# A change to a kernel

A Trainium2 kernel in Tile. Each change is traced through the code before it is run; then its result is given, and at the end why.

## The kernel

This version passes the check below.

~~~python
from collections import defaultdict
from contextlib import ExitStack
import concourse.bass as bass
import concourse.tile as tile
from concourse import mybir
from concourse.masks import make_identity
from concourse._compat import with_exitstack
F32 = mybir.dt.float32
I32 = mybir.dt.int32
AF = mybir.ActivationFunctionType
ALU = mybir.AluOpType
AX = mybir.AxisListType
PSUM = bass.MemoryType.PSUM
DRAM = bass.MemoryType.DRAM
@with_exitstack
def kernel_body(
    ctx: ExitStack,
    tc: tile.TileContext,
    x: bass.AP,
    src: bass.AP,
    mask: bass.AP,
    wqT: bass.AP,
    bq: bass.AP,
    wkT: bass.AP,
    bk: bass.AP,
    wvT: bass.AP,
    bv: bass.AP,
    lut: bass.AP,
    gate_idxT: bass.AP,
    up_idxT: bass.AP,
    down_idxT: bass.AP,
    out: bass.AP,
):
    nc = tc.nc
    P = 128
    B, C, T = x.shape
    HEADS, D = 16, 16
    LUT = lut.shape[0]
    INTER = gate_idxT.shape[1]
    NEG = 1.0e6
    EPS = 1e-5
    QK = 0.25
    NCH = T // P
    NCC = C // P
    NK = B * NCC
    NU = 2 * NK
    NH = T // P
    NO = (INTER + P - 1) // P
    AHEAD = 7
    NSTEP = NCH * NU
    PIECE = INTER // 4
    FIRST = 3
    ctx.enter_context(tc.manual_schedule())
    cpool = ctx.enter_context(tc.tile_pool(name="const", bufs=1))
    wpool = ctx.enter_context(tc.tile_pool(name="ffnw", bufs=1))
    rpool = ctx.enter_context(tc.tile_pool(name="res", bufs=2))
    xpool = ctx.enter_context(tc.tile_pool(name="xT", bufs=3))
    dpool = ctx.enter_context(tc.tile_pool(name="dram", bufs=1, space=DRAM))
    ps_a = ctx.enter_context(tc.tile_pool(name="ps_a", bufs=2, space=PSUM))
    ps_b = ctx.enter_context(tc.tile_pool(name="ps_b", bufs=4, space=PSUM))
    ident = cpool.tile([P, P], F32, tag="ident", name="ident")
    make_identity(nc, ident)
    eps = cpool.tile([P, 1], F32, tag="eps", name="eps")
    nc.vector.memset(eps, EPS)
    lut_b = cpool.tile([P, LUT], F32, tag="lut", name="lut_b")
    lut_x = cpool.tile([P, LUT // 2], I32, tag="lutx", name="lut_x")
    wg = wpool.tile([P, NH, INTER], F32, tag="wg", name="wg")
    wu = wpool.tile([P, NH, INTER], F32, tag="wu", name="wu")
    mcomp = cpool.tile([P, B, 32], F32, tag="mcomp", name="mcomp")
    x2_d = [dpool.tile([P, T], F32, tag=f"x2_{k}", name=f"x2_{k}") for k in range(NK)]
    def row_stats(pool, mv, xt, name):
        st = pool.tile([P, 6], F32, tag="bn", name=f"bn_{name}")
        nc.vector.bn_stats(st, xt)
        nc.vector.bn_aggr(mv, st)
    def row_rstd(mv, rstd, nmr):
        nc.scalar.activation(rstd, mv[:, :, 1], AF.Sqrt, bias=eps)
        nc.vector.reciprocal(rstd, rstd)
        nc.vector.scalar_tensor_tensor(nmr, mv[:, :, 0], -1.0, rstd, ALU.mult, ALU.mult)
    lut_i = lut_b.bitcast(I32)
    def look_up(pool, dst, it, name):
        rows, n = it.shape
        v = nc.vector
        def new(tag):
            return pool.tile([P, n], I32, tag=tag, name=f"{tag}_{name}")[:rows]
        m, ops = [], []
        def low():
            m.append(new("b0"))
            v.tensor_scalar(m[0], it, 31, 31, ALU.logical_shift_left, ALU.arith_shift_right)
        def bit(i):
            m.append(new(f"b{i}"))
            v.tensor_scalar(m[i], it, 1 << i, None, ALU.bitwise_and)
        ops.append(low)
        for i in range(1, 4):
            ops.append(lambda i=i: bit(i))
        d = dst.bitcast(I32)
        got = {}
        def leaf(k, to):
            a, c = lut_x[:rows, k : k + 1], lut_i[:rows, 2 * k : 2 * k + 1]
            v.tensor_scalar(to, m[0], a, c, ALU.bitwise_and, ALU.bitwise_xor)
            got[k] = to
        def join(level, k, k2):
            v.copy_predicated(got[k], m[level], got[k2])
        ops.append(lambda: leaf(0, d))
        ops.append(lambda: leaf(1, new("ta")))
        ops.append(lambda: join(1, 0, 1))
        ops.append(lambda: leaf(2, new("tb")))
        ops.append(lambda: leaf(3, new("ta")))
        ops.append(lambda: join(1, 2, 3))
        ops.append(lambda: join(2, 0, 2))
        ops.append(lambda: leaf(4, new("tb")))
        ops.append(lambda: leaf(5, new("ta")))
        ops.append(lambda: join(1, 4, 5))
        ops.append(lambda: leaf(6, new("tc")))
        ops.append(lambda: leaf(7, new("ta")))
        ops.append(lambda: join(1, 6, 7))
        ops.append(lambda: join(2, 4, 6))
        ops.append(lambda: join(3, 0, 4))
        return ops
    xTs = {}
    mvs = cpool.tile([P, NK, 2], F32, tag="mvs", name="mvs")
    rstds = cpool.tile([P, NK], F32, tag="rstds", name="rstds")
    nmrs = cpool.tile([P, NK], F32, tag="nmrs", name="nmrs")
    x2s, xns = {}, {}
    def load_x2(k):
        x2s[k] = rpool.tile([P, T], F32, tag="x2", name=f"x2t_{k}", bufs=4)
        nc.sync.dma_start(x2s[k], x2_d[k])
        return x2s[k]
    def stats2(k):
        row_stats(rpool, mvs[:, k, :], x2s.pop(k), f"f{k}")
    def rstd2(lo, hi):
        at = slice(4 * lo, 4 * hi)
        row_rstd(mvs[:, at, :], rstds[:, at], nmrs[:, at])
    def norm2(k):
        xns[k] = rpool.tile([P, T], F32, tag="xn2", name=f"xn2_{k}", bufs=2)
        nc.vector.tensor_scalar(
            xns[k], x2s.pop(k), rstds[:, k : k + 1], nmrs[:, k : k + 1], ALU.mult, ALU.add
        )
    def turn2(k):
        n, t = divmod(k, 4)
        if t == 0:
            xTs[n] = xpool.tile([P, NH, 4 * P], F32, tag="xT", name=f"xT_{n}")
        pt = ps_b.tile([P, 512], F32, tag="b", name=f"pt_{k}")
        xn = xns.pop(k)
        for h in range(NH):
            nc.tensor.transpose(pt[:, h * P : (h + 1) * P], xn[:, h * P : (h + 1) * P], ident)
        nc.scalar.copy(xTs[n][:, :, t * P : (t + 1) * P], pt.rearrange("p (h r) -> p h r", r=P))
    with ExitStack() as att:
        ac = att.enter_context(tc.tile_pool(name="att_const", bufs=1))
        p1 = att.enter_context(tc.tile_pool(name="att1", bufs=1))
        p2 = att.enter_context(tc.tile_pool(name="att2", bufs=2))
        pp = att.enter_context(tc.tile_pool(name="att_p", bufs=3))
        lp = att.enter_context(tc.tile_pool(name="lookup", bufs=1))
        wq = ac.tile([P, NCC, C], F32, tag="wq", name="wq")
        wk = ac.tile([P, NCC, C], F32, tag="wk", name="wk")
        wv = ac.tile([P, NCC, C], F32, tag="wv", name="wv")
        bvb = ac.tile([P, C], F32, tag="bvb", name="bvb")
        rows = ac.tile([B * NCH + 2 * NCC, P], F32, tag="rows", name="rows")
        cols = ac.tile([P, B * NCH + 2 * NCC], F32, tag="cols", name="cols")
        bqc = cols[:, B * NCH : B * NCH + NCC]
        bkc = cols[:, B * NCH + NCC : B * NCH + 2 * NCC]
        mrows = ac.tile([P, T], F32, tag="mrows", name="mrows")
        mq16, mk16 = mrows[0:B], mrows[32 : 32 + B]
        ones = mrows[96:104]
        mv1 = ac.tile([P, NK, 2], F32, tag="mv1", name="mv1")
        rstd1 = ac.tile([P, NK], F32, tag="rstd1", name="rstd1")
        nmr1 = ac.tile([P, NK], F32, tag="nmr1", name="nmr1")
        qps = [ac.tile([P, T], F32, tag=f"qp{i}", name=f"qp{i}") for i in range(4)]
        kps = [ac.tile([P, T], F32, tag=f"kp{i}", name=f"kp{i}") for i in range(4)]
        vas = [ac.tile([P, NCH, HEADS, 32], F32, tag=f"va{i}", name=f"va{i}") for i in range(2)]
        qds = [dpool.tile([8, 32, T], F32, tag=f"qd{i}", name=f"qd{i}") for i in range(2)]
        kds = [dpool.tile([8, 32, T], F32, tag=f"kd{i}", name=f"kd{i}") for i in range(2)]
        def times(row, n):
            return row.rearrange("p (o t) -> p o t", o=1).to_broadcast([1, n, T])
        xss = {}
        def load_xs(b):
            for o in range(NCC):
                xss[b, o] = rpool.tile([P, T], F32, tag="x2", name=f"xs_{b}_{o}", bufs=4)
                nc.sync.dma_start(xss[b, o], x[b, o * P : (o + 1) * P, :])
        def stats1(b):
            for o in range(NCC):
                row_stats(p2, mv1[:, b * NCC + o, :], xss.pop((b, o)), f"a{b}_{o}")
        def rstd1_of(lo, hi):
            at = slice(lo * NCC, hi * NCC)
            row_rstd(mv1[:, at, :], rstd1[:, at], nmr1[:, at])
        inp = {}
        def load_b(b):
            xn = p2.tile([P, NCC, T], F32, tag="xn", name=f"xn_{b}")
            nc.sync.dma_start(xn, x[b].rearrange("(o p) t -> p o t", p=P))
            cx = p2.tile([P, NCC, T], F32, tag="ctx", name=f"ctx_{b}")
            nc.sync.dma_start(cx, src[b].rearrange("(o p) t -> p o t", p=P))
            mb = p2.tile([P, T], F32, tag="mb", name=f"mb_{b}")
            nc.sync.dma_start(mb, mask[b, 0].partition_broadcast(P))
            inp[b] = (cx, xn, mb)
        def norm1(b, eng):
            xn = inp[b][1]
            for o in range(NCC):
                i = b * NCC + o
                eng.tensor_scalar(
                    xn[:, o, :], xn[:, o, :], rstd1[:, i : i + 1], nmr1[:, i : i + 1],
                    ALU.mult, ALU.add,
                )
        def set_ones(i):
            t = vas[i].rearrange("p c (h e) d -> p c h e d", e=2)
            for e in range(2):
                nc.gpsimd.memset(t[:, :, :, e, 16 * (1 - e) : 16 * (2 - e)], 1.0)
        cx0 = p2.tile([P, NCC, T], F32, tag="ctx", name="ctx_0")
        xn0 = p2.tile([P, NCC, T], F32, tag="xn", name="xn_0")
        mb0 = p2.tile([P, T], F32, tag="mb", name="mb_0")
        inp[0] = (cx0, xn0, mb0)
        for o in range(NCC):
            nc.sync.dma_start(xn0[:, o, :], x[0, o * P : (o + 1) * P, :])
        nc.scalar.dma_start(wk, wkT.rearrange("(o p) n -> p o n", p=P))
        nc.scalar.dma_start(cx0, src[0].rearrange("(o p) t -> p o t", p=P))
        nc.sync.dma_start(mk16, mask[:, 0, :])
        nc.sync.dma_start(mb0, mask[0, 0].partition_broadcast(P))
        w0 = pp.tile([P, 4, NCC, P], F32, tag="pt", name="w0")
        nc.gpsimd.memset(w0, 0.0)
        nc.gpsimd.memset(ones, 1.0)
        brow = pp.tile([P, P], F32, tag="pt", name="brow")
        nc.vector.memset(brow, 0.0)
        nc.vector.memset(brow[0:64, 16:P:32], NEG / QK)
        for i in range(2):
            nc.vector.memset(brow[64:P, 16 + i : P : 32], 1.0)
        mbk = pp.tile([P, T], F32, tag="pt", name="mbk")
        nc.sync.dma_start(mbk, mask[0, 0].partition_broadcast(P))
        nc.sync.dma_start(wq, wqT.rearrange("(o p) n -> p o n", p=P))
        for i, w in enumerate((bq, bk)):
            for e in range(2):
                at = 64 * i + 32 * e
                nc.gpsimd.dma_start(
                    brow[at : at + 1].rearrange("o (j e d) -> o j e d", e=2, d=D)[:, :, 0],
                    w[0:P].rearrange("(o j e d) -> o j e d", o=1, e=2, d=D)[:, :, e],
                )
        n = B * NCH
        nc.gpsimd.dma_start(rows[0:n], mask.rearrange("b o (c p) -> (b o c) p", p=P))
        for i, w in enumerate((bq, bk)):
            at = n + NCC * i
            nc.gpsimd.dma_start(rows[at : at + NCC], w.rearrange("(o p) -> o p", p=P))
        nc.gpsimd.dma_start(mq16, mask[:, 0, :])
        nc.scalar.dma_start(wv, wvT.rearrange("(o p) n -> p o n", p=P))
        nc.scalar.dma_start(bvb, bv.partition_broadcast(P))
        nc.scalar.dma_start(lut_b, lut.partition_broadcast(P))
        zeros = rpool.tile([P, T], F32, tag="rb", name="zeros", bufs=1)
        nc.gpsimd.memset(zeros, 0.0)
        def fill_rows():
            for i in (1, 0):
                nc.gpsimd.dma_start(kds[i][:, 18:32, :], zeros[0 : 8 * 14])
                nc.gpsimd.dma_start(qds[i][:, 17:32, :], zeros[0 : 8 * 15])
                nc.gpsimd.dma_start(kds[i][:, 17, :], ones)
        def load_mcomp():
            for h in range(8):
                nc.gpsimd.dma_start(
                    mcomp[16 * h : 16 * (h + 1)],
                    mask[:, 0, :].rearrange("b (a f) -> a b f", f=32),
                )
        def pad(i, e):
            w = (wk, wq)[i]
            to = w0[:, 2 * i + e].rearrange("p o (j r) -> p o j r", r=32)[:, :, :, 0:16]
            of = w[:, :, 0:P].rearrange("p o (j e d) -> p o j e d", e=2, d=D)[:, :, :, e]
            if i == 0:
                nc.vector.tensor_copy(to, of)
            else:
                nc.vector.tensor_scalar(to, of, QK, None, ALU.mult)
        def first_tile(which, e):
            i, to, m = (0, kps[e], mbk) if which == "k" else (1, qps[e], mb0)
            ps = ps_b.tile([P, 512], F32, tag="b", name=f"p{which}_first{e}")
            for o in range(NCC):
                nc.tensor.matmul(
                    ps, w0[:, 2 * i + e, o, :], inp[0][i][:, o, :],
                    start=(o == 0), stop=(o == NCC - 1),
                )
            at = 64 * (1 - i) + 32 * e
            nc.vector.scalar_tensor_tensor(to, ps, bcol[:, at : at + 1], m, ALU.add, ALU.mult)
        def warm(n):
            for _ in range(n):
                ps = ps_b.tile([P, 512], F32, tag="b", name="warm")
                nc.tensor.transpose(ps[:, :P], ident, ident)
        warm(60)
        nc.vector.tensor_scalar(mk16, mk16, -1.0, None, ALU.add)
        nc.sync.dma_start(mbk[16:P:32, :], times(mk16[0:1], 4))
        nc.sync.dma_start(mbk[17:P:32, :], ones[0:4])
        for o in range(NCC):
            row_stats(p2, mv1[:, o, :], xn0[:, o, :], f"a0_{o}")
        pad(0, 0)
        rstd1_of(0, 1)
        norm1(0, nc.vector)
        pad(1, 0)
        pc = ps_b.tile([P, 512], F32, tag="b", name="pbrow")
        nc.tensor.transpose(pc[:, :P], brow, ident)
        bcol = pp.tile([P, P], F32, tag="pt", name="bcol")
        nc.vector.tensor_copy(bcol[:, 64:P], pc[:, 64:P])
        nc.vector.tensor_scalar(bcol[:, 0:64], pc[:, 0:64], QK, None, ALU.mult)
        first_tile("k", 0)
        first_tile("q", 0)
        pc = ps_b.tile([P, 512], F32, tag="b", name="pcols")
        n += 2 * NCC
        nc.tensor.transpose(pc[:, :n], rows[:n], ident[:n, :n])
        nc.vector.tensor_copy(cols, pc[:, :n])
        nc.vector.tensor_scalar(bqc, bqc, QK, None, ALU.mult)
        nc.vector.tensor_scalar(mq16, mq16, NEG, None, ALU.mult)
        def lut_diff():
            pairs = lut_i.rearrange("p (k two) -> p two k", two=2)
            nc.vector.tensor_tensor(lut_x, pairs[:, 0], pairs[:, 1], ALU.bitwise_xor)
        nat = {}
        def project(k, which):
            b, oc = divmod(k, NCC)
            cx, xn, mb = inp[b]
            w, src_t = (wk, cx) if which == "k" else (wq, xn)
            ps = ps_b.tile([P, 512], F32, tag="b", name=f"p{which}_{k}")
            for o in range(NCC):
                nc.tensor.matmul(
                    ps, w[:, o, oc * P : (oc + 1) * P], src_t[:, o, :],
                    start=(o == 0), stop=(o == NCC - 1),
                )
            t = p1.tile([P, T], F32, tag=f"nat{which}", name=f"nat{which}_{k}")
            if which == "k":
                nc.scalar.activation(t, ps, AF.Identity, bias=bkc[:, oc : oc + 1])
            else:
                nc.scalar.activation(t, ps, AF.Identity, bias=bqc[:, oc : oc + 1], scale=QK)
            nc.gpsimd.tensor_tensor(t, t, mb, ALU.mult)
            nat[which, k] = t
        def send(k, which):
            b = k // NCC
            d, m16 = (kds, mk16) if which == "k" else (qds, mq16)
            nc.sync.dma_start(d[k % 2][:, 16, :], times(m16[b : b + 1], 8))
            nc.sync.dma_start(d[k % 2][:, 0:16, :], nat.pop((which, k)))
        def fetch(k, e):
            i = 2 * (k % 2) + e
            for d, tiles in ((kds, kps), (qds, qps)):
                nc.sync.dma_start(tiles[i], d[k % 2].rearrange("(j e) r t -> e j r t", e=2)[e])
        def project_v(k, i):
            b, half = divmod(k, 2)
            cx = inp[b][0]
            c = 2 * half + i
            ps = ps_b.tile([P, 512], F32, tag="b", name=f"pv_{b}_{c}")
            for o in range(NCC):
                nc.tensor.matmul(
                    ps[:, :C], cx[:, o, c * P : (c + 1) * P], wv[:, o, :],
                    start=(o == 0), stop=(o == NCC - 1),
                )
            vt = p2.tile([P, C], F32, tag="vt", name=f"vt_{b}_{c}")
            nc.scalar.copy(vt, ps[:, :C])
            nc.gpsimd.tensor_tensor(vt, vt, bvb, ALU.add)
            v4 = vt.rearrange("p (h e d) -> p e h d", e=2, d=D)
            a4 = vas[b % 2][:, c].rearrange("p (h e) d -> p e h d", e=2)
            m = cols[:, b * NCH + c : b * NCH + c + 1]
            for e in range(2):
                nc.gpsimd.tensor_scalar(
                    a4[:, e, :, 16 * e : 16 * e + 16], v4[:, e], m, None, ALU.mult
                )
        nms, pts, us = {}, {}, {}
        def scores(sa, sb):
            ua, ca = divmod(sa, NCH) if sa is not None else (None, None)
            ub, cb = divmod(sb, NCH) if sb is not None else (None, None)
            if ca == 0:
                nms[ua] = p2.tile([P, 4, NCH], F32, tag="nm", name=f"nm_{ua}")
            if sb is not None:
                pts[sb] = pp.tile([P, 4, T], F32, tag="pt", name=f"pt_{ub}_{cb}")
            pairs = []
            for half in range(2):
                pa = None
                pbs = {}
                if sa is not None:
                    pa = ps_a.tile([P, 2, 512], F32, tag="a", name=f"pa_{ua}_{ca}_{half}")
                for jj in range(2):
                    if sa is not None:
                        j = 2 * half + jj
                        at = slice(32 * j, 32 * j + 32)
                        nc.tensor.matmul(
                            pa[:, jj, :], qps[ua % 4][at, ca * P : (ca + 1) * P],
                            kps[ua % 4][at, :], start=True, stop=True,
                        )
                    if sb is not None:
                        j = 2 * (1 - half) + jj
                        at = slice(32 * j, 32 * j + 32)
                        pb = ps_b.tile([P, 512], F32, tag="b", name=f"pb_{ub}_{cb}_{j}")
                        nc.tensor.matmul(
                            pb, kps[ub % 4][at, cb * P : (cb + 1) * P],
                            qps[ub % 4][at, :], start=True, stop=True,
                        )
                        pbs[j] = pb
                pairs.append((half, pa, pbs))
            for half, pa, pbs in pairs:
                if pa is not None:
                    nc.vector.tensor_reduce(
                        nms[ua][:, 2 * half : 2 * half + 2, ca], pa, AX.X, ALU.max, negate=True
                    )
                for j, pb in pbs.items():
                    nc.scalar.activation(pts[sb][:, j, :], pb, AF.Exp)
        def turn_max(u):
            ps = ps_b.tile([P, 512], F32, tag="b", name=f"pmx_{u}")
            nm = nms.pop(u).rearrange("p j c -> p (j c)")
            nc.tensor.transpose(ps[: 4 * NCH, :P], nm, ident)
            mx = p2.tile([4 * NCH, P], F32, tag="mx", name=f"mx_{u}")
            nc.vector.tensor_copy(mx, ps[: 4 * NCH, :P])
            nc.gpsimd.dma_start(qps[u % 4][17 : P : 32, :].rearrange("j (c t) -> j c t", t=P), mx)
        def apply_v(u, half):
            k, e = divmod(u, 2)
            b, oc = divmod(k, NCC)
            ps = ps_b.tile([P, 512], F32, tag="b", name=f"pv_{u}_{half}")
            for i in range(2):
                c = 2 * half + i
                pt = pts.pop(NCH * u + c)
                for j in range(4):
                    nc.tensor.matmul(
                        ps[32 * j : 32 * j + 32, :], vas[b % 2][:, c, 8 * oc + 2 * j + e, :],
                        pt[:, j, :], start=(i == 0), stop=(i == 1),
                    )
            us[u, half] = rpool.tile([P, T], F32, tag=f"us{half}", name=f"us_{u}_{half}", bufs=5 - 4 * half)
            nc.scalar.copy(us[u, half], ps)
        dens, rbs = {}, {}
        def add_halves(u):
            a, b = us[u, 0], us.pop((u, 1))
            nc.gpsimd.tensor_tensor(a, a, b, ALU.add)
        def take_sums(k, e):
            if e == 0:
                dens[k] = rpool.tile([P, 32], F32, tag="den", name=f"den_{k}")
            s = us[2 * k + e, 0][16 * (1 - e) : P : 32, :]
            nc.sync.dma_start(
                dens[k][64 * e : 64 * e + 64, :], s.rearrange("j (a f) -> j a f", f=32)
            )
        def merge(k):
            a, b = us[2 * k, 0], us.pop((2 * k + 1, 0))
            for j in range(4):
                at = slice(32 * j + 16, 32 * j + 32)
                nc.sync.dma_start(a[at, :], b[at, :])
        def invert(k):
            d = dens[k]
            nc.vector.reciprocal(d, d)
            nc.vector.tensor_tensor(d, d, mcomp[:, k // NCC, :], ALU.mult)
        def send_sums(k):
            d = dens.pop(k)
            rd = dpool.tile([8, T], F32, tag=f"rd{k % 2}", name=f"rd_{k}")
            for e in range(2):
                nc.sync.dma_start(
                    rd.rearrange("(j e) t -> e j t", e=2)[e], d[64 * e : 64 * e + 64, :]
                )
            rbs[k] = rd
        def spread_sums(k):
            rb = rpool.tile([P, T], F32, tag="rb", name=f"rb_{k}", bufs=1)
            nc.sync.dma_start(
                rb, rbs[k].rearrange("h (o t) -> h o t", o=1).to_broadcast([8, 16, T])
            )
            b, oc = divmod(k, NCC)
            xr = rpool.tile([P, T], F32, tag="xr", name=f"xr_{k}", bufs=1)
            nc.sync.dma_start(xr, x[b, oc * P : (oc + 1) * P, :])
            rbs[k] = (rb, xr)
        def finish_rows(k):
            rb, xr = rbs.pop(k)
            u = us.pop((2 * k, 0))
            nc.gpsimd.tensor_tensor(rb, u, rb, ALU.mult)
            nc.gpsimd.tensor_tensor(xr, xr, rb, ALU.add)
            nc.sync.dma_start(x2_d[k], xr)
        lumps, after = defaultdict(list), defaultdict(list)
        for u in range(NU):
            lumps[4 * u + 2].append(lambda u=u: apply_v(u, 0))
            lumps[4 * u + 4].append(lambda u=u: apply_v(u, 1))
            after[4 * u + 5].append(lambda u=u: add_halves(u))
        lumps[-7].append(lambda: project(1, "k"))
        lumps[-6].append(lambda: project(1, "q"))
        after[-7].append(lambda: (pad(0, 1), pad(1, 1)))
        lumps[-5].append(lambda: first_tile("k", 1))
        lumps[-4].append(lambda: first_tile("q", 1))
        after[-6].append(lambda: send(1, "k"))
        after[-5].append(lambda: send(1, "q"))
        after[-2].append(lambda: fetch(1, 0))
        lumps[-1].append(lambda: project(2, "k"))
        lumps[0].append(lambda: project(2, "q"))
        after[1] += [lambda: send(2, "k"), lambda: send(2, "q")]
        for k in range(1, NK):
            t = 8 * k
            if k > 2:
                lumps[t - 21].append(lambda k=k: project(k, "q"))
                lumps[t - 17].append(lambda k=k: project(k, "k"))
                after[t - 19].append(lambda k=k: send(k, "q"))
                after[t - 15].append(lambda k=k: send(k, "k"))
            if k > 1:
                after[t - 12].append(lambda k=k: fetch(k, 0))
            after[t - 8].append(lambda k=k: fetch(k, 1))
        for k in range(NK):
            t = 8 * k
            after[t + 7].append(lambda k=k: take_sums(k, 0))
            after[t + 11].append(lambda k=k: (take_sums(k, 1), merge(k)))
            after[t + 13].append(lambda k=k: invert(k))
            after[t + 14].append(lambda k=k: send_sums(k))
            after[t + 17].append(lambda k=k: spread_sums(k))
            after[t + 19].append(lambda k=k: finish_rows(k))
        for u in range(NU):
            lumps[4 * u - 3].append(lambda u=u: turn_max(u))
        lumps[-3].append(lambda: project_v(0, 0))
        lumps[-2] += [lambda: project_v(0, 1), lambda: project_v(1, 0)]
        lumps[-1].append(lambda: project_v(1, 1))
        for k in range(2, NK):
            for i in range(2):
                lumps[8 * k - 15 + 4 * i].append(lambda k=k, i=i: project_v(k, i))
        for b in range(2, B):
            after[16 * b - 31].append(lambda b=b: load_b(b))
            after[16 * b - 25].append(lambda b=b: norm1(b, nc.gpsimd))
        stats_at = {1: -2, 2: 1, 3: 2, 4: 4, 5: 5}
        for b in range(6, B):
            stats_at[b] = 3 * (b - 6) + 9
        for b in range(1, B):
            if b > 2:
                after[stats_at[b] - 3].append(lambda b=b: load_xs(b))
            after[stats_at[b]].append(lambda b=b: stats1(b))
        for lo, hi in ((1, 2), (2, 6), (6, B)):
            after[stats_at[hi - 1]].append(lambda lo=lo, hi=hi: rstd1_of(lo, hi))
        after[-8] += [fill_rows, lambda: (load_xs(1), load_b(1), load_piece(lp, 0))]
        after[-7].append(lambda: set_ones(0))
        after[-4].append(lambda: set_ones(1))
        after[-2].append(lambda: norm1(1, nc.gpsimd))
        after[-2].append(lambda: load_xs(2))
        after[2].append(load_mcomp)
        after[-1].append(lut_diff)
        pieces = [
            (w, idx, h, k)
            for k in range(4)
            for w, idx in ((wg, gate_idxT), (wu, up_idxT))
            for h in range(NH)
        ]
        EARLY = 24
        its = {}
        def load_piece(pool, i):
            w, idx, h, k = pieces[i]
            it = pool.tile([P, PIECE], I32, tag="idx", name=f"idx_{i}", bufs=2)
            nc.sync.dma_start(it, idx[h * P : (h + 1) * P, k * PIECE : (k + 1) * PIECE])
            its[i] = it
        def lookups(pool, lo, hi):
            if lo not in its:
                load_piece(pool, lo)
            for i in range(lo, hi):
                w, idx, h, k = pieces[i]
                ops = look_up(pool, w[:, h, k * PIECE : (k + 1) * PIECE], its.pop(i), f"{i}")
                if i + 1 < hi:
                    load_piece(pool, i + 1)
                for op in ops:
                    op()
                    yield
        early = lookups(lp, 0, EARLY)
        busy = {s for s in stats_at.values()} | {4 * u - 3 for u in range(NU)}
        NT = 4 * FIRST
        turns = NSTEP - 2 * NT
        for i in range(NT):
            after[turns - 5 - 3 * (NT - i)].append(lambda i=i: load_x2(i))
            after[turns - 3 - 3 * (NT - i)].append(lambda i=i: stats2(i))
            busy.add(turns - 3 - 3 * (NT - i))
            after[turns - 3 + 2 * i].append(lambda i=i: load_x2(i))
            after[turns + 2 * i].append(lambda i=i: norm2(i))
            lumps[turns + 1 + 2 * i].append(lambda i=i: turn2(i))
        after[turns - 4].append(lambda: rstd2(0, FIRST))
        for s in range(min(min(after), min(lumps)), NSTEP + 2):
            sa = s + AHEAD if 0 <= s + AHEAD < NSTEP else None
            sb = s if 0 <= s < NSTEP else None
            if sa is not None or sb is not None:
                scores(sa, sb)
            for fn in lumps.pop(s, ()):
                fn()
            for fn in after.pop(s, ()):
                fn()
            if s >= 0:
                n = 0 if s in stats_at.values() else 1 if s in busy else 2
                for _ in range(n + (3 if sa is None else 0)):
                    next(early, None)
        for _ in early:
            pass
        for s in sorted(lumps):
            for fn in lumps[s]:
                fn()
        last = []
        for s in sorted(after):
            last += after[s]
    with ExitStack() as ffn:
        wd_pool = ffn.enter_context(tc.tile_pool(name="wd", bufs=1))
        lp = ffn.enter_context(tc.tile_pool(name="lookup2", bufs=1))
        f1 = ffn.enter_context(tc.tile_pool(name="ffn1", bufs=1))
        wd = wd_pool.tile([P, NO, T], F32, tag="wd", name="wd")
        nblocks = NK // 4
        def rows_of(o):
            return min(P, INTER - o * P)
        def lookups_d():
            for o in range(NO):
                rows = rows_of(o)
                it = lp.tile([P, T], I32, tag="idx", name=f"idx_d{o}", bufs=2)
                nc.sync.dma_start(it[:rows], down_idxT[o * P : o * P + rows, :])
                for op in look_up(lp, wd[:rows, o, :], it[:rows], f"d{o}"):
                    op()
                    yield
        hts = {n: [] for n in range(nblocks)}
        def gate_up(n, o):
            rows = rows_of(o)
            at = slice(o * P, o * P + rows)
            ps = ps_a.tile([P, 2, 512], F32, tag="a", name=f"pgu_{n}_{o}")
            for i, w in enumerate((wg, wu)):
                for h in range(NH):
                    nc.tensor.matmul(
                        ps[:rows, i, :], w[:, h, at], xTs[n][:, h, :],
                        start=(h == 0), stop=(h == NH - 1),
                    )
            sg = rpool.tile([P, 4 * P], F32, tag="us0", name=f"sg_{n}_{o}", bufs=5)
            nc.scalar.activation(sg[:rows], ps[:rows, 0, :], AF.Silu)
            ht = f1.tile([P, 4 * P], F32, tag="ht", name=f"ht_{n}_{o}", bufs=FIRST * NO + 1)
            nc.vector.tensor_tensor(ht[:rows], sg[:rows], ps[:rows, 1, :], ALU.mult)
            hts[n].append((ht, rows))
        def down(n):
            hs = hts.pop(n)
            for t in range(4):
                xr = load_x2(4 * n + t)
                po = ps_b.tile([P, 512], F32, tag="b", name=f"po_{n}_{t}")
                for o, (ht, rows) in enumerate(hs):
                    nc.tensor.matmul(
                        po, ht[:rows, t * P : (t + 1) * P], wd[:rows, o, :],
                        start=(o == 0), stop=(o == NO - 1),
                    )
                ob = rpool.tile([P, T], F32, tag=("rb", "xr")[t % 2], name=f"ob_{n}_{t}", bufs=1)
                nc.vector.tensor_tensor(ob, po, xr, ALU.add)
                b, o = divmod(4 * n + t, NCC)
                nc.sync.dma_start(out[b, o * P : (o + 1) * P, :], ob)
        def preparing(n):
            k = 4 * n
            def at(i):
                if n >= nblocks:
                    return
                if i == 0:
                    for t in range(4):
                        load_x2(k + t)
                elif i == 1:
                    for t in range(4):
                        stats2(k + t)
                    rstd2(n, n + 1)
                    load_x2(k)
                elif i <= 9:
                    t = (i - 2) // 2
                    if i % 2:
                        turn2(k + t)
                    else:
                        norm2(k + t)
                        if t < 3:
                            load_x2(k + t + 1)
            return at
        late = lookups(lp, EARLY, len(pieces))
        late_d = lookups_d()
        def fill(n):
            for _ in range(n):
                if next(late, 1) == 1:
                    next(late_d, None)
        for o in range(NO):
            for n in range(FIRST):
                gate_up(n, o)
                if (o, n) == (0, 0):
                    for fn in last:
                        fn()
                fill(11)
        for _ in late:
            pass
        for _ in late_d:
            pass
        for n in range(FIRST):
            xTs.pop(n)
        prep = preparing(FIRST)
        for n in range(FIRST):
            down(n)
            for i in range(4 * n, 4 * n + 4):
                prep(i)
        for n in range(FIRST, nblocks):
            prep = preparing(n + 1)
            for o in range(NO):
                gate_up(n, o)
                prep(o)
            xTs.pop(n)
            down(n)
_INS = [
    ("x", False),
    ("ctx_2048", False),
    ("mask_Bx1x2048_fk1", False),
    ("L0_xattn_Wq", True),
    ("L0_xattn_bq", False),
    ("L0_xattn_Wk", True),
    ("L0_xattn_bk", False),
    ("L0_xattn_Wv", True),
    ("L0_xattn_bv", False),
    ("L0_ffn_lut", False),
    ("L0_ffn_gate_idx", True),
    ("L0_ffn_up_idx", True),
    ("L0_ffn_down_idx", True),
]
_OUTS = [((16, 256, 512), "float32")]
def kernel(**inputs):
    import numpy as _np
    import concourse.bacc as _bacc
    import concourse.tile as _tile
    from concourse import mybir as _mybir
    from concourse.bass_utils import run_bass_kernel_spmd as _run
    nc = _bacc.Bacc("TRN2", target_bir_lowering=False, num_devices=1)
    arrays, args = {}, []
    for name, turned in _INS:
        a = _np.asarray(inputs[name])
        a = _np.ascontiguousarray(a.T if turned else a)
        arrays[f"in_{name}_dram"] = a
        args.append(
            nc.dram_tensor(
                f"in_{name}_dram", a.shape, _mybir.dt.from_np(a.dtype), kind="ExternalInput"
            ).ap()
        )
    for i, (shape, dtype) in enumerate(_OUTS):
        dt = _mybir.dt.from_np(_np.dtype(dtype))
        args.append(nc.dram_tensor(f"out_{i}_dram", shape, dt, kind="ExternalOutput").ap())
    with _tile.TileContext(nc) as tc:
        kernel_body(tc, *args)
    r = _run(nc, [arrays], core_ids=[0])
    return r.results[0]["out_0_dram"]
~~~

## The check

Each version is built for the chip and then run in the instruction-level simulator with its race detector on. The run must end, and the outputs must be finite and agree with the reference within bounds. A version can fail by a data race, a semaphore race, a deadlock, NaN or inf, wrong values, a read of memory that it has not written, or a refusal by the build. The simulator fills memory that was never written with NaN and refuses most reads of bytes that still belong to an earlier tile. Tile gives a tile its slot at its first write; tiles of one tag take their slots in the order in which the code first writes them, while other ready work may be reordered; a deadlock over slots is found when the kernel is built. The race detector takes semaphore waits and drains, with what follows from them, as order. Queue order serves between TensorE's matmuls and transposes, except in the row-tile case below; on another engine it does not order a compute instruction's write after an earlier compute instruction's read, whatever the distance. It also counts as data races, when nothing orders them, two engines on one PSUM bank and 32-partition quadrant, reads included; two matmuls from different row tiles of one tiling mode into one bank and quadrant; and two Pool instructions in which different Q7 cores both read or both write the same 16 partitions, the cores being counted from each operand's start partition. A wait on an engine's compute instruction covers its earlier compute instructions. Most reads of SBUF or PSUM bytes last written under another tensor's name are refused, padding included.

## Change 1, to the kernel above

~~~diff
--- before.py
+++ after.py
@@ -81,7 +81,7 @@
         rows, n = it.shape
         v = nc.vector
         def new(tag):
-            return pool.tile([P, n], I32, tag=tag, name=f"{tag}_{name}")[:rows]
+            return pool.tile([P, PIECE], I32, tag=tag, name=f"{tag}_{name}")[:rows, :n]
         m, ops = [], []
         def low():
             m.append(new("b0"))
@@ -121,6 +121,7 @@
     rstds = cpool.tile([P, NK], F32, tag="rstds", name="rstds")
     nmrs = cpool.tile([P, NK], F32, tag="nmrs", name="nmrs")
     x2s, xns = {}, {}
+    x3pool = []
     def load_x2(k):
         x2s[k] = rpool.tile([P, T], F32, tag="x2", name=f"x2t_{k}", bufs=4)
         nc.sync.dma_start(x2s[k], x2_d[k])
@@ -138,8 +139,12 @@
     def turn2(k):
         n, t = divmod(k, 4)
         if t == 0:
-            xTs[n] = xpool.tile([P, NH, 4 * P], F32, tag="xT", name=f"xT_{n}")
-        pt = ps_b.tile([P, 512], F32, tag="b", name=f"pt_{k}")
+            pool = xpool if n % 4 < FIRST else x3pool[0]
+            xTs[n] = pool.tile([P, NH, 4 * P], F32, tag="xT", name=f"xT_{n}")
+        if n < FIRST:
+            pt = ps_b.tile([P, 512], F32, tag="b", name=f"pt_{k}")
+        else:
+            pt = ps_a.tile([P, 2, 512], F32, tag="a", name=f"pt_{k}")[:, 0, :]
         xn = xns.pop(k)
         for h in range(NH):
             nc.tensor.transpose(pt[:, h * P : (h + 1) * P], xn[:, h * P : (h + 1) * P], ident)
@@ -504,7 +509,7 @@
                 after[stats_at[b] - 3].append(lambda b=b: load_xs(b))
             after[stats_at[b]].append(lambda b=b: stats1(b))
         for lo, hi in ((1, 2), (2, 6), (6, B)):
-            after[stats_at[hi - 1]].append(lambda lo=lo, hi=hi: rstd1_of(lo, hi))
+            after[stats_at[hi - 1] + (lo > 1)].append(lambda lo=lo, hi=hi: rstd1_of(lo, hi))
         after[-8] += [fill_rows, lambda: (load_xs(1), load_b(1), load_piece(lp, 0))]
         after[-7].append(lambda: set_ones(0))
         after[-4].append(lambda: set_ones(1))
@@ -518,7 +523,7 @@
             for w, idx in ((wg, gate_idxT), (wu, up_idxT))
             for h in range(NH)
         ]
-        EARLY = 24
+        EARLY = 22
         its = {}
         def load_piece(pool, i):
             w, idx, h, k = pieces[i]
@@ -540,14 +545,17 @@
         busy = {s for s in stats_at.values()} | {4 * u - 3 for u in range(NU)}
         NT = 4 * FIRST
         turns = NSTEP - 2 * NT
+        for i in range(16):
+            after[turns - 9 - 3 * (16 - i)].append(lambda i=i: load_x2(i))
+            after[turns - 5 - 3 * (16 - i)].append(lambda i=i: stats2(i))
+            busy.add(turns - 5 - 3 * (16 - i))
         for i in range(NT):
-            after[turns - 5 - 3 * (NT - i)].append(lambda i=i: load_x2(i))
-            after[turns - 3 - 3 * (NT - i)].append(lambda i=i: stats2(i))
-            busy.add(turns - 3 - 3 * (NT - i))
             after[turns - 3 + 2 * i].append(lambda i=i: load_x2(i))
             after[turns + 2 * i].append(lambda i=i: norm2(i))
             lumps[turns + 1 + 2 * i].append(lambda i=i: turn2(i))
-        after[turns - 4].append(lambda: rstd2(0, FIRST))
+        after[turns - 6].append(lambda: rstd2(0, 4))
+        for i in range(2):
+            after[NSTEP - 3 + 2 * i].append(lambda i=i: load_x2(NT + i))
         for s in range(min(min(after), min(lumps)), NSTEP + 2):
             sa = s + AHEAD if 0 <= s + AHEAD < NSTEP else None
             sb = s if 0 <= s < NSTEP else None
@@ -558,7 +566,7 @@
             for fn in after.pop(s, ()):
                 fn()
             if s >= 0:
-                n = 0 if s in stats_at.values() else 1 if s in busy else 2
+                n = 0 if s in stats_at.values() else 1 if s in busy or s > turns - 54 else 2
                 for _ in range(n + (3 if sa is None else 0)):
                     next(early, None)
         for _ in early:
@@ -571,21 +579,67 @@
             last += after[s]
     with ExitStack() as ffn:
         wd_pool = ffn.enter_context(tc.tile_pool(name="wd", bufs=1))
-        lp = ffn.enter_context(tc.tile_pool(name="lookup2", bufs=1))
-        f1 = ffn.enter_context(tc.tile_pool(name="ffn1", bufs=1))
+        xep = ffn.enter_context(tc.tile_pool(name="xe", bufs=2))
+        x3pool.append(ffn.enter_context(tc.tile_pool(name="xT3", bufs=1)))
+        first = ffn.enter_context(ExitStack())
+        sp = first.enter_context(tc.tile_pool(name="ffns", bufs=1))
+        lp = first.enter_context(tc.tile_pool(name="lookup2", bufs=1))
+        f1 = first.enter_context(tc.tile_pool(name="ffn1", bufs=4))
         wd = wd_pool.tile([P, NO, T], F32, tag="wd", name="wd")
+        sw = sp.tile([P, 3, 2, INTER], F32, tag="sw", name="sw")
         nblocks = NK // 4
+        hds = [dpool.tile([NO, P, 4 * P], F32, tag=f"h{n}", name=f"h_{n}") for n in range(nblocks)]
+        v = nc.vector
         def rows_of(o):
             return min(P, INTER - o * P)
+        def store_h(n, o, ht, rows):
+            nc.sync.dma_start(hds[n][o, :rows, :], ht[:rows])
+        a11, a12 = wg[:, 0:2], wg[:, 2:4]
+        a21, a22 = wu[:, 0:2], wu[:, 2:4]
+        def combine_w(lo, hi):
+            at = slice(lo, hi)
+            s1, s2, s4 = (sw[:, i, :, at] for i in range(3))
+            yield v.tensor_tensor(s1, a21[:, :, at], a22[:, :, at], ALU.add)
+            yield v.tensor_tensor(s2, s1, a11[:, :, at], ALU.subtract)
+            yield v.tensor_tensor(a21[:, :, at], a11[:, :, at], a21[:, :, at], ALU.subtract)
+            yield v.tensor_tensor(s4, a12[:, :, at], s2, ALU.subtract)
+        xes = {}
+        def combine_x(p):
+            x1, x2 = xTs[2 * p], xTs[2 * p + 1]
+            b11, b21, b12, b22 = x1[:, 0:2], x1[:, 2:4], x2[:, 0:2], x2[:, 2:4]
+            xe = xes[p] = xep.tile([P, 3, 2, 4 * P], F32, tag="xe", name=f"xe_{p}")
+            yield v.tensor_tensor(xe[:, 0], b22, b12, ALU.subtract)
+            yield v.tensor_tensor(b12, b12, b11, ALU.subtract)
+            yield v.tensor_tensor(xe[:, 1], b22, b12, ALU.subtract)
+            yield v.tensor_tensor(xe[:, 2], b21, xe[:, 1], ALU.subtract)
         def lookups_d():
+            half = T // 2
             for o in range(NO):
                 rows = rows_of(o)
-                it = lp.tile([P, T], I32, tag="idx", name=f"idx_d{o}", bufs=2)
-                nc.sync.dma_start(it[:rows], down_idxT[o * P : o * P + rows, :])
-                for op in look_up(lp, wd[:rows, o, :], it[:rows], f"d{o}"):
-                    op()
-                    yield
-        hts = {n: [] for n in range(nblocks)}
+                for i in range(2):
+                    at = slice(i * half, (i + 1) * half)
+                    it = lp.tile([P, PIECE], I32, tag="idx", name=f"idx_d{o}_{i}", bufs=2)
+                    it = it[:rows, :half]
+                    nc.sync.dma_start(it, down_idxT[o * P : o * P + rows, at])
+                    for op in look_up(lp, wd[:rows, o, at], it, f"d{o}_{i}"):
+                        op()
+                        yield
+        def between():
+            yield from combine_w(P, 3 * P)
+            yield from combine_w(3 * P, 5 * P)
+            yield from lookups(lp, EARLY, 24)
+            yield from combine_w(5 * P, 8 * P)
+            ready.add(5)
+            yield from lookups(lp, 24, len(pieces))
+            yield from combine_w(8 * P, INTER)
+            ready.add(8)
+            yield from combine_w(0, P)
+            yield from lookups_d()
+        ready = set()
+        todo = between()
+        def fill(n):
+            for _ in range(n):
+                next(todo, None)
         def gate_up(n, o):
             rows = rows_of(o)
             at = slice(o * P, o * P + rows)
@@ -598,75 +652,151 @@
                     )
             sg = rpool.tile([P, 4 * P], F32, tag="us0", name=f"sg_{n}_{o}", bufs=5)
             nc.scalar.activation(sg[:rows], ps[:rows, 0, :], AF.Silu)
-            ht = f1.tile([P, 4 * P], F32, tag="ht", name=f"ht_{n}_{o}", bufs=FIRST * NO + 1)
-            nc.vector.tensor_tensor(ht[:rows], sg[:rows], ps[:rows, 1, :], ALU.mult)
-            hts[n].append((ht, rows))
+            ht = f1.tile([P, 4 * P], F32, tag="ht", name=f"ht_{n}_{o}")
+            v.tensor_tensor(ht[:rows], sg[:rows], ps[:rows, 1, :], ALU.mult)
+            store_h(n, o, ht, rows)
+        def unit(p, o, hooks):
+            rows = rows_of(o)
+            at = slice(o * P, o * P + rows)
+            x1, x2, xe = xTs[2 * p], xTs[2 * p + 1], xes[p]
+            b11, b21, b22, t1 = x1[:, 0:2], x1[:, 2:4], x2[:, 2:4], x2[:, 0:2]
+            def product(i, a, b):
+                ps = ps_b.tile([P, 512], F32, tag="b", name=f"p{i}_{p}_{o}")[:rows]
+                for h in range(2):
+                    nc.tensor.matmul(ps, a[:, h, at], b[:, h, :], start=h == 0, stop=h == 1)
+                return ps
+            def add(to, ps, other):
+                v.tensor_tensor(to, ps, other, ALU.add)
+            p1 = rpool.tile([P, 4 * P], F32, tag="us1", name=f"p1_{p}_{o}", bufs=1)[:rows]
+            nc.scalar.copy(p1, product(1, a11, b11))
+            w = rpool.tile([P, 4 * P], F32, tag="us0", name=f"w_{p}_{o}", bufs=5)[:rows]
+            add(w, product(6, sw[:, 1], xe[:, 1]), p1)
+            hooks[0]()
+            fill(2)
+            sg = rpool.tile([P, 4 * P], F32, tag="rb", name=f"sg_{p}_{o}", bufs=1)[:rows]
+            add(sg, product(2, a12, b21), p1)
+            nc.scalar.activation(sg, sg, AF.Silu)
+            fill(3)
+            r = rpool.tile([P, 4 * P], F32, tag="us0", name=f"r_{p}_{o}", bufs=5)[:rows]
+            add(r, product(7, a21, xe[:, 0]), w)
+            hooks[1]()
+            fill(2)
+            p5 = product(5, sw[:, 0], t1)
+            add(w, p5, w)
+            hb = f1.tile([P, 4 * P], F32, tag="ht", name=f"hb_{p}_{o}")[:rows]
+            add(hb, p5, r)
+            fill(2)
+            ha = f1.tile([P, 4 * P], F32, tag="ht", name=f"ha_{p}_{o}")[:rows]
+            add(ha, product(4, a22, xe[:, 2]), r)
+            nc.gpsimd.tensor_tensor(ha, ha, sg, ALU.mult)
+            store_h(2 * p, o, ha, rows)
+            hooks[2]()
+            fill(2)
+            add(w, product(3, sw[:, 2], b22), w)
+            nc.scalar.activation(w, w, AF.Silu)
+            nc.gpsimd.tensor_tensor(hb, hb, w, ALU.mult)
+            store_h(2 * p + 1, o, hb, rows)
+            fill(3)
+        order = [(p, o) for o in range(1, 8) for p in range(2)]
+        order += [(p, o) for p in range(2) for o in range(8, NO)]
+        order += [(p, o) for p in range(2, 4) for o in range(NO)]
+        hooks = defaultdict(list)
+        def turn_blocks(n, at):
+            k = 4 * n
+            def step(i):
+                if i:
+                    turn2(k + i - 1)
+                if i < 8:
+                    norm2(k + i)
+                if i + 3 < 8:
+                    load_x2(k + i + 3)
+                if i == 8:
+                    for _ in combine_x(n // 2):
+                        pass
+            for i in range(3):
+                hooks[at - 1, 2].append(lambda i=i: load_x2(k + i))
+            for i in range(9):
+                hooks[at + i // 3, i % 3].append(lambda i=i: step(i))
+        turn_blocks(4, order.index((1, 8)))
+        turn_blocks(6, order.index((2, 2)))
+        for i in range(8):
+            k = 4 * 4 + 2 * i
+            hooks[i, 0].append(lambda k=k: (load_x2(k), load_x2(k + 1)))
+            hooks[i + 1, 0].insert(0, lambda k=k: (stats2(k), stats2(k + 1)))
+        hooks[9, 1].append(lambda: rstd2(4, nblocks))
+        norm2(4 * FIRST)
+        norm2(4 * FIRST + 1)
+        load_x2(4 * FIRST + 2)
+        load_x2(4 * FIRST + 3)
+        gate_up(0, 0)
+        for fn in last:
+            fn()
+        turn2(4 * FIRST)
+        turn2(4 * FIRST + 1)
+        norm2(4 * FIRST + 2)
+        norm2(4 * FIRST + 3)
+        gate_up(1, 0)
+        turn2(4 * FIRST + 2)
+        turn2(4 * FIRST + 3)
+        for _ in combine_x(0):
+            pass
+        fill(8)
+        gate_up(2, 0)
+        fill(10)
+        gate_up(3, 0)
+        for _ in combine_x(1):
+            pass
+        fill(2)
+        def run(fns):
+            for fn in fns:
+                fn()
+        hs = {}
+        for i, (p, o) in enumerate(order):
+            if p < 2 and o in (5, 8):
+                while o not in ready:
+                    fill(1)
+            if (p, o) == (3, 2):
+                parts = [xpool.tile([P, NH, 4 * P], F32, tag="xT", name=f"h0_{j}") for j in range(2)]
+                parts.append(xep.tile([P, 3, 2, 4 * P], F32, tag="xe", name="h0_2")
+                             .rearrange("p a b t -> p (a b) t"))
+                hs[0] = []
+                for j, part in enumerate(parts):
+                    for q in range(4 * j, min(4 * j + 4, NO)):
+                        hs[0].append(part[:, q - 4 * j, :])
+                for j, part in enumerate(parts[:2]):
+                    nc.sync.dma_start(part, hds[0][4 * j : 4 * j + 4].rearrange("o p t -> p o t"))
+                nc.sync.dma_start(parts[2][:, 0:2], hds[0][8:10].rearrange("o p t -> p o t"))
+                rows = rows_of(NO - 1)
+                nc.sync.dma_start(parts[2][:rows, 2, :], hds[0][NO - 1, :rows, :])
+            unit(p, o, [lambda i=i, j=j: run(hooks.pop((i, j), ())) for j in range(3)])
+        for _ in todo:
+            pass
+        first.close()
+        hp = ffn.enter_context(tc.tile_pool(name="ffnh", bufs=2))
+        def load_h(n):
+            h = hp.tile([P, NO, 4 * P], F32, tag="h", name=f"h_{n}")
+            rows = rows_of(NO - 1)
+            nc.sync.dma_start(h[:, 0 : NO - 1, :], hds[n][0 : NO - 1].rearrange("o p t -> p o t"))
+            nc.sync.dma_start(h[:rows, NO - 1, :], hds[n][NO - 1, :rows, :])
+            hs[n] = [h[:, o, :] for o in range(NO)]
         def down(n):
-            hs = hts.pop(n)
+            xrs = [load_x2(4 * n + t) for t in range(4)]
+            if n + 1 < nblocks:
+                load_h(n + 1)
             for t in range(4):
-                xr = load_x2(4 * n + t)
                 po = ps_b.tile([P, 512], F32, tag="b", name=f"po_{n}_{t}")
-                for o, (ht, rows) in enumerate(hs):
+                for o in range(NO):
+                    rows = rows_of(o)
                     nc.tensor.matmul(
-                        po, ht[:rows, t * P : (t + 1) * P], wd[:rows, o, :],
+                        po, hs[n][o][:rows, t * P : (t + 1) * P], wd[:rows, o, :],
                         start=(o == 0), stop=(o == NO - 1),
                     )
                 ob = rpool.tile([P, T], F32, tag=("rb", "xr")[t % 2], name=f"ob_{n}_{t}", bufs=1)
-                nc.vector.tensor_tensor(ob, po, xr, ALU.add)
+                v.tensor_tensor(ob, po, xrs[t], ALU.add)
                 b, o = divmod(4 * n + t, NCC)
                 nc.sync.dma_start(out[b, o * P : (o + 1) * P, :], ob)
-        def preparing(n):
-            k = 4 * n
-            def at(i):
-                if n >= nblocks:
-                    return
-                if i == 0:
-                    for t in range(4):
-                        load_x2(k + t)
-                elif i == 1:
-                    for t in range(4):
-                        stats2(k + t)
-                    rstd2(n, n + 1)
-                    load_x2(k)
-                elif i <= 9:
-                    t = (i - 2) // 2
-                    if i % 2:
-                        turn2(k + t)
-                    else:
-                        norm2(k + t)
-                        if t < 3:
-                            load_x2(k + t + 1)
-            return at
-        late = lookups(lp, EARLY, len(pieces))
-        late_d = lookups_d()
-        def fill(n):
-            for _ in range(n):
-                if next(late, 1) == 1:
-                    next(late_d, None)
-        for o in range(NO):
-            for n in range(FIRST):
-                gate_up(n, o)
-                if (o, n) == (0, 0):
-                    for fn in last:
-                        fn()
-                fill(11)
-        for _ in late:
-            pass
-        for _ in late_d:
-            pass
-        for n in range(FIRST):
-            xTs.pop(n)
-        prep = preparing(FIRST)
-        for n in range(FIRST):
-            down(n)
-            for i in range(4 * n, 4 * n + 4):
-                prep(i)
-        for n in range(FIRST, nblocks):
-            prep = preparing(n + 1)
-            for o in range(NO):
-                gate_up(n, o)
-                prep(o)
-            xTs.pop(n)
+            hs.pop(n)
+        for n in range(nblocks):
             down(n)
 _INS = [
     ("x", False),
~~~

### Trace

**Step 1. Hunks in order.**
- `new(tag)`: temporaries become `[P, PIECE]`, sliced `[:rows, :n]`.
- `turn2`: block 3 mod 4 goes to `x3pool`; blocks from 3 on use `ps_a` for PSUM.
- `rstd1_of`: one step later for groups with `lo > 1`.
- `EARLY` 24 to 22; a new pacing count for `early`.
- Statistics for 16 row tiles move earlier, `rstd2(0, 4)`, two extra `load_x2`.
- FFN: pools `xe`, `xT3`, `ffns`; DRAM `hds`; seven-product `unit`; hooks; reloaded h; `down` last.

**Step 2. Sizes.** T=512, C=256, B=16, so NK=32, NSTEP=256, nblocks=8. INTER is not printed. The loads `hds[0][8:10]` and `NO - 1` fit NO=11, and `PIECE = INTER // 4` covers everything only if 4 divides INTER. The deciding demand is column 8P=1024 after piece group 2, that is 3*PIECE >= 1024, INTER >= 1368. An INTER of 1368, 1376 or 1408 meets it; the line that fixes INTER is absent.

**Step 3. Is the algebra right?** A11, A12 are the wg halves; A21, A22 the wu halves; B columns are two blocks. `combine_w` gives S1=A21+A22, S2=S1-A11, A21 becomes A11-A21=S3, S4=A12-S2. `combine_x` gives xe0=B22-B12 from the old B12, then B12 becomes T1=B12-B11, xe1=B22-T1=T2, xe2=B21-T2.
In `unit`: w=P1+P6; sg=P1+P2=C11; r=w+P7; w+=P5; hb=r+P5=C22; ha=r+A22·xe2. The usual form subtracts A22(T2-B21), and xe2 has the opposite sign, so the add is right: ha=C21. Lastly w+=P3 gives C12. Stores are silu(C11)*C21 to block 2p and silu(C12)*C22 to 2p+1. These are gate times up for each block.

**Step 4. Are in-place operands changed too soon?** `gate_up(0,0)` and `gate_up(1,0)` precede `combine_x(0)`; `gate_up(2,0)` and `gate_up(3,0)` precede `combine_x(1)`. They read columns 0:P of wg and wu. The fills before the last of them total 18: eight `combine_w` yields on P to 5P, then ten lookup operations. `combine_w(0, P)` comes much later in `between`.

**Step 5. Are columns ready?** 22 pieces finish groups 0 and 1, at least 684 columns, above 5P=640. Units o=1..4 need eight yields, and 20 have run. For o=5, the `while o not in ready` loop runs past pieces 22 and 23 and `combine_w(5P, 8P)`. For o=8 it runs past the remaining pieces and `combine_w(8P, INTER)`. Unit (2,0) needs `combine_w(0, P)`: ready 8 is followed at once by its four yields, and unit (0,8) alone fills 14.

**Step 6. x2 slots, four.** Statistics: load at 175+3i, read at 179+3i, so at most two are live; the last read is 224 and `rstd2(0,4)` is at 226. Norm loads are at 229+2i and reads at 232+2i; tile 11 is read at 254. Tiles 12 and 13 load at 253 and 255: at most two or three live. In the FFN both are normalised before 14 and 15 load.
Hooks: `[i,0]` holds the previous statistics first (`insert(0`), then two loads. These end at unit 8; `rstd2(4, 8)` runs at unit 9. `turn_blocks(4, 17)` loads three at unit 16, then each step frees one before loading one. `down` loads four after all previous readers have been issued. No wait points forward. `xn2` with two slots: `turn2(k+i-1)` precedes `norm2(k+i)`.

**Step 7. xT and xe slots.** Order index (1,8) is 17; (0,10), the last reader of xT 0 and 1 and xe 0, is 16. Steps finish in unit 19 and pair 2 begins at 20. Blocks 6 and 7 turn in units 22 to 24, after pair 1 ended at 19; pair 3 starts at 31. At (3,2) the h0 tiles take the slots of xT 4 and 5 and of xe 2, whose last reader was (2,10). Could xT 3 collide with xT 7? It has its own pool, and its last reader is unit 19.

**Step 8. Other tags.** us0 with five slots: before `last`, us of units 60, 62 and 63 can still be live, and one sg makes four. In `unit`, only w and r are live. us1 and rb each have one slot; p1 ends with sg's add and sg with the Pool multiply, both before the next unit. ht has four slots, each freed by its store. ps_b has four banks; p5's two readers are issued before the next product.

**Step 9. Space in bytes, INTER=1368.** const 512+32+64+32+2048+256+128+128=3200. ffnw 43776. res 64+8192+4096+10240+2048+256+2048+2048=28992. xT 24576. Together 100544. FFN: wd 22528, xe 24576, xT3 8192, sw 32832, lookup2 9*1376=12384, ht 8192: 108704. The total is 209248. The Trainium skill's SBUF page leaves about 208 KiB, 212992. At INTER=1408 the total becomes 211776, which still fits. After `first.close()`, 53408 is freed and ffnh takes 45056.

**Step 10. Lookups.** `half`=256 fits in PIECE. `it[:rows, :half]` gives the shape that `look_up` reads. Two idx slots hold the current piece and the prefetch; all temporaries are read under the name just written. wd is complete after `for _ in todo`.

**Step 11. Reloaded h.** hds block 0 receives o=0 from `gate_up`, o=1..10 from units; blocks 4 to 7 get all o from units. Row NO-1 is loaded and read only for `:rows`. `h0_2` viewed as six columns supplies q=8..10. load_h(3) reuses h_1's slot after down(1)'s matmuls. DRAM tiles order the load after the store, since Tile tracks their accesses.

**Step 12. Legality and moved reads.** Every VectorE add has one PSUM input, within the Trainium skill's PSUM rule; Pool multiplies touch only SBUF at start partition 0. The transposes in ps_a use one bank of a two-bank tile. `rstd1_of(2, 6)` now runs at step 6, and its first user `norm1(2)` is at 7; group 6 on runs at 37, before 71. The moved statistics read x2_15 at 220, stored at 139.

**Step 13. Weighing.** No certain fault appears. The riskiest access is the in-place T1 in xT blocks read as `t1`; it is closed by `gate_up` preceding `combine_x`, with slots reused only after the pair's last unit. The remaining doubts are the unprinted INTER, the narrow space and fp32 rounding in the seven-product form, which should stay small. The forecast is a pass.

Verdict before the run: it passes the check (chance of passing: 86 in 100).

### Result

The version passed the check. It also gave the right result on a Trainium2 chip.

## Why change 1 passed

A near version read memory that it had not written, or went out of bounds:

~~~text
RuntimeError: Attempt to read data for sbuf tensor sw_10548 (id: 1209) accessed memory that's potentially conflicting with
  - mb_15_8724 (line 196, id: 989)
~~~

From that version to this one:

~~~diff
--- before.py
+++ after.py
@@ -634,4 +634,5 @@
             yield from combine_w(8 * P, INTER)
             ready.add(8)
+            yield from combine_w(0, P)
             yield from lookups_d()
         ready = set()
~~~

The easiest place to break is columns 0 to 128 of `sw`. The pairs 0 and 1 take `o` = 0 through `gate_up`, so their units start at `o` = 1; `order` gives pairs 2 and 3 `range(NO)`, and unit (2,0), index 20, reads `sw[:, 1]` at columns 0:P in product 6. The only writer of those columns is `yield from combine_w(0, P)`, placed after `ready.add(8)`. Before (0,8) the fills total 20 + 14 × 14 = 216, and the four yields of `combine_w(0, P)` are numbers 207 to 210; the loop at (0,8) would guarantee 8 in `ready` in any case. The writes are therefore issued before unit (2,0). They also come after the last `gate_up`, which still needs plain `wu` there, since `combine_w` overwrites `a21` in place.

The near version differs by that one line. Its message names `sw_10548` read over bytes of `mb_15_8724`, an attention tile whose pool had closed. The message does not print the columns; the read is likely product 6 of unit (2,0), the first matmul to use unwritten columns of `sw`. The deciding rule is the check's: most reads of bytes last written under another tensor's name are refused, and this one was. Without the line, `a21` would also stay uncombined there, so values would be wrong as well (not run).

The trace in hindsight. The forecast was right. Step 5 decided it: it names `combine_w(0, P)` as what unit (2,0) needs and counts the 14 fills, which recount correctly. Step 13 put the chief risk in the in-place `t1` instead; the near run puts it in the unwritten part of `sw`. Two statements are false. Step 12 says "Every VectorE add has one PSUM input"; the adds that build `s1` in `combine_w` have none, and those in `unit` have one. Step 5 says that the `while o not in ready` loops run past the pieces; they never turn, since a piece takes 19 yields, so 5 is ready after 50 yields and 8 after 206, while 132 fills precede (0,5) and 216 precede (0,8). The space sum of 209248 bytes, the slot counts and the unit indices recount correctly. Steps 2 and 9 rest on an unprinted `INTER`; the pass settles that it builds, and that rounding in the seven-product form stays within bounds.

To carry over. When a change replaces direct operands by precombined ones and fills them in column ranges, check that the ranges cover every column the later loops read, including a first range skipped by the early iterations, and that each is issued before its first reader.
